# A change to a kernel

A Trainium2 kernel in raw Bass. Each change is traced through the code before it is run; then its result is given, and at the end why.

## The inputs

From the reference program:

~~~python
kernel_name = 'mk_hybrid_d1_jaxref_r8_f1d7cb'
~~~

The reference program's inputs, by name, type and shape:

~~~text
L0_attn_a_hidden_states: float32 [1, 2048, 256]
L0_attn_a_Wq: float32 [256, 384]
L0_attn_a_Wk: float32 [256, 384]
L0_attn_a_Wv: float32 [256, 384]
L0_attn_a_Wa: float32 [256, 6]
L0_attn_a_Wb: float32 [256, 6]
L0_attn_a_Wg: float32 [256, 384]
L0_attn_a_Wo: float32 [384, 256]
L0_attn_a_conv_q: float32 [384, 4]
L0_attn_a_conv_k: float32 [384, 4]
L0_attn_a_conv_v: float32 [384, 4]
L0_attn_a_rms_w: float32 [64]
L0_attn_b_Wq: float32 [256, 256]
L0_attn_b_Wkv: float32 [256, 64]
L0_attn_b_Wk: float32 [64, 256]
L0_attn_b_Wv: float32 [64, 256]
L0_attn_b_Wo: float32 [256, 256]
L0_ffn_gate_up_proj: float32 [8, 352, 256]
L0_ffn_down_proj: float32 [8, 256, 176]
L0_ffn_router_w: float32 [8, 256]
~~~

## The kernel

This version passes the check below. Parts that the changes do not touch are left out, as marked.

~~~python
from contextlib import ExitStack
import numpy as np
import concourse.bass as bass
from concourse import mybir
P = 128
F32 = mybir.dt.float32
F32R = mybir.dt.float32r
BF16 = mybir.dt.bfloat16
I32 = mybir.dt.int32
U32 = mybir.dt.uint32
ALU = mybir.AluOpType
ACT = mybir.ActivationFunctionType
AX = mybir.AxisListType
T, D = 2048, 256
KD = D // P
CH = 512
NCH = T // CH
TPC = CH // P
PAD = 4
EPS = 1e-5
HA, HV, TAPS = 6, 64, 4
# ... lines 22 to 26 left out
HB, HD = 16, 16
# ... lines 28 to 31 left out
STK = 3 * HD
# ... lines 33 to 37 left out
def before(it, k=1, n=1):
    return it * n + k
def build(nc, t, out):
    ctx = ExitStack()
    with ctx:
        def sb(name, shape, dt=F32):
            return ctx.enter_context(nc.sbuf_tensor(name, shape, dt))
# ... lines 45 to 51 left out
        xTh = sb("xTh", [P, KD, PAD + T], F32R)
        xTl = sb("xTl", [P, KD, PAD + T], F32R)
        xn = sb("xn", [P, T // P, D])
# ... lines 55 to 59 left out
        ident = sb("ident_sb", [P, P])
        bank = [ctx.enter_context(nc.psum_tensor(f"bank{i}", [P, 2, CH], F32)) for i in range(4)]
        psY = bank[3]
# ... lines 63 to 67 left out
        class Tail:
            def __init__(self, ph, base=0):
# ... lines 70 to 77 left out
                self.xn_ready = early_sem(f"xn{ph}")
                self.xT_ready = early_sem(f"xT{ph}")
# ... lines 80 to 94 left out
        def tail_xn_dve(dve, tl, it):
            dve.wait_ge(tl.mv_ready, now(it + tl.turn0, TPC, TPC))
            dve.wait_ge(tl.rstd_ready, now(it + tl.turn0))
            dve.wait_ge(tl.xT_ready, before(it + tl.turn0))
# ... lines 99 to 112 left out
        def tail_pe(pe, tl, it):
# ... lines 114 to 117 left out
            last.then_inc(tl.xT_ready, 1)
        def tail_act(act, tl, it):
            act.wait_ge(tl.xT_ready, now(it + tl.turn0))
            act.activation(xTh[:, :, bass.ds(it * CH + tl.base, CH)], psY[:], ACT.Copy).then_inc(tl.xh_ready, 1)
# ... lines 122 to 128 left out
        with nc.Block() as block:
            @block.sync
            def _(sp):
                sp.dma_start(ident[:], t["ident"]).then_inc(consts_in, 16)
# ... lines 133 to 178 left out
        recurrence(nc, ctx, rec_ctx, rec_wts, x, xn, xTh, xTl, yT, psY, bank, tl, credit, tail_stats_dve, tail_xn_dve, tail_split_dve,
                   tail_pool, tail_pe, tail_act, early_sem, ident, minus_half, m)
# ... lines 181 to 185 left out
        common = (x, xn, xTh, xTl, stats, meanvar, vareps, rstd, minus_half, bank, sem)
        with ExitStack() as at_ctx:
            at = AttentionConstants(nc, at_ctx, t, sem)
            experts(nc, m, back, *common, ffn_sems, ident, last=False, at=at)
            attention(nc, at, m, back, *common, ident)
        experts(nc, m, back, *common, ffn_sems, ident, last=True, out=out, stored=stored)
def heads_of_tile(u):
    return [p // 32 if u == 0 else 4 + (p % 64) // 32 for p in range(P)]
def recurrence_weights(nc, ctx, prep, t, sem):
    def sb(name, shape, dt=F32):
        return ctx.enter_context(nc.sbuf_tensor(name, shape, dt))
# ... lines 197 to 231 left out
    def load(sp):
        for dst, src in loads:
            sp.dma_start(dst, src).then_inc(a_in, 16)
# ... lines 235 to 272 left out
def recurrence(nc, octx, ctx, wts, x, xn, xTh, xTl, yT, psY, bank, tl, credit, tail_stats_dve, tail_xn_dve, tail_split_dve,
               tail_pool, tail_pe, tail_act, osem, ident, minus_half, m):
    wfh, wfl, wvh, wvl, wgh, wgl, woh, wol, wabh, wabl, sel, selr, headsum, convv, rmsw, sscale = wts
    with ctx:
        def sb(name, shape, dt=F32):
            return ctx.enter_context(nc.sbuf_tensor(name, shape, dt))
# ... lines 279 to 330 left out
        ROUTED_AT = NCH // 2
        SENT_AHEAD = 12
        with nc.Block() as block:
            @block.tensor
            def _(pe):
# ... lines 336 to 409 left out
                def project_out(it):
                    pe.wait_ge(ol_ready, now(it))
                    pe.wait_ge(tl.xl_ready, before(it + tl.turn0))
                    for i in range(TPC):
                        n = 0
                        for g in range(GT):
                            for oo, ww in ((oh, woh), (ol, woh), (oh, wol)):
                                last = pe.matmul(yT[:, i * D:(i + 1) * D], oo[:, g, i * P:(i + 1) * P], ww[:, g],
                                                 start=n == 0, stop=n == 3 * GT - 1)
                                n += 1
                    last.then_inc(tl.y_ready, 1)
# ... lines 421 to 465 left out
            def _(act):
# ... lines 467 to 472 left out
                def values_out(it):
                    act.wait_ge(halo_done, before(it))
                    for i in range(VT):
                        act.wait_ge(vg_ready, now(it, i + 1, NVG))
                        act.activation(vraw[:, i, PAD:PAD + CH], psV[:, i % 2], ACT.Copy).then_inc(vg_out, 1)
# ... lines 478 to 524 left out
            def _(dve):
# ... lines 526 to 543 left out
                def taps(it, j):
                    for i in range(VT):
                        src = vraw[:, i, PAD - TAPS + 1 + j:PAD - TAPS + 1 + j + CH]
# ... lines 547 to 651 left out
class Routed:
    def __init__(self, nc, octx, t, sem):
        def sb(name, shape, dt=F32):
            return octx.enter_context(nc.sbuf_tensor("f_" + name, shape, dt))
# ... lines 656 to 667 left out
        self.both = sb("both", [P, NE, TH], BF16)
# ... lines 669 to 692 left out
        self.xn_done, self.xT_done, self.xh_done, self.xl_done = sem("f_xn"), sem("f_xT"), sem("f_xh"), sem("f_xl")
    def load(self, sp, t):
# ... lines 695 to 701 left out
        for h in range(2):
            sp.dma_start(self.xs[h].rearrange("(t p) d -> p t d", p=P),
                         self.zero[:].unsqueeze(1).broadcast_to([P, SLOT_TILES, D])).then_inc(self.filled, 16)
# ... lines 705 to 740 left out
def pe_ranks(pe, m, turn, h, dst):
# ... lines 742 to 744 left out
    pe.matmul(dst[:, NE * NTH:2 * NE * NTH], m.ones[:], chosen, start=True, stop=True).then_inc(m.pre_ready, 1)
# ... lines 746 to 867 left out
def dve_unit_norm(dve, m, xn, meanvar, rstd, xblk, c):
    dve.wait_ge(m.rstd_done, c + 1)
    dve.tensor_scalar(xn[:, c], xblk(c), meanvar[:, 0, 0:1], rstd[:, 0:1], ALU.subtract, ALU.mult).then_inc(m.xn_done, 1)
def pe_unit_transposed(pe, m, xn, ident, psZ, c, users=1):
    pe.wait_ge(m.xn_done, c + 1)
    if c >= users:
        pe.wait_ge(m.xl_done, c - users + 1)
    for k in range(KD):
        mm = pe.transpose(psZ[:, k * P:(k + 1) * P], xn[:, c, k * P:(k + 1) * P], ident[:])
    mm.then_inc(m.xT_done, 1)
def act_unit_high(act, m, xTh, psZ, c):
    act.wait_ge(m.xT_done, c + 1)
    act.activation(xTh[:, :, c * P:(c + 1) * P], psZ[:, 0:D].rearrange("p (k c) -> p k c", k=KD), ACT.Copy).then_inc(m.xh_done, 1)
def dve_unit_low(dve, m, xTh, xTl, psZ, c):
    dve.wait_ge(m.xh_done, c + 1)
    dve.tensor_tensor(xTl[:, :, c * P:(c + 1) * P], psZ[:, 0:D].rearrange("p (k c) -> p k c", k=KD),
                      xTh[:, :, c * P:(c + 1) * P].bitcast(F32), ALU.subtract).then_inc(m.xl_done, 1)
def experts(nc, m, back, x, xn, xTh, xTl, stats, meanvar, vareps, rstd, minus_half, bank, osem, sems, ident, last,
# ... lines 886 to 896 left out
    with ctx:
        def sb(name, shape, dt=F32):
            return ctx.enter_context(nc.sbuf_tensor(f"f{turn + 1}_{name}", shape, dt))
# ... lines 900 to 908 left out
        psG, psH, psY = bank[0], bank[1], bank[2]
# ... lines 910 to 927 left out
        with nc.Block() as block:
# ... lines 929 to 1042 left out
            def _(act):
                def x_out(j):
# ... lines 1045 to 1048 left out
                    act.activation(xt[:, g % 2], psX[:, 0:D], ACT.Copy).then_inc(xt_done, 1)
# ... lines 1050 to 1055 left out
                def y_copy(j):
# ... lines 1057 to 1060 left out
                    act.activation(yout[:, g % YB], psY[:, g % 2, 0:D], ACT.Copy).then_inc(y_done, 1)
# ... lines 1062 to 1182 left out
class AttentionConstants:
    names = ("bkv", "bq", "bk", "bv", "bo")
    def __init__(self, nc, ctx, t, osem):
        def sb(name, shape, dt=F32):
            return ctx.enter_context(nc.sbuf_tensor("b_" + name, shape, dt))
# ... lines 1188 to 1190 left out
        self.src = t
# ... lines 1192 to 1198 left out
        self.QS, self.KS = sb("QS", [P, HB // 2, 6 * P], F32R), sb("KS", [P, HB // 2, 6 * P], F32R)
# ... lines 1200 to 1207 left out
    def load(self, sp):
        for n in self.names[:-1]:
            src = self.src[n].rearrange("(k p) m -> p k m", p=P) if n in ("bq", "bkv") else self.src[n]
            sp.dma_start(self.raw[n], src).then_inc(self.w_in[n], 16)
        sp.dma_start(self.maskf[:], self.src["bmask"]).then_inc(self.mask_in, 16)
        sp.dma_start(self.later[:], self.src["blater"]).then_inc(self.mask_in, 16)
    def load_last(self, sp):
        sp.wait_ge(self.wl_done, 2)
        sp.dma_start(self.raw["bo"], self.src["bo"].rearrange("(k p) m -> p k m", p=P)).then_inc(self.w_in["bo"], 16)
    def weight_high(self, act, i):
        n = self.names[i]
        act.wait_ge(self.w_in[n], 16)
        act.activation(self.wh[n][:], self.raw[n], ACT.Copy).then_inc(self.wh_done, 1)
# ... lines 1221 to 1224 left out
    def constants(self, dve, ident):
        dve.wait_ge(self.mask_in, 32)
        dve.tensor_copy(self.maskT[:], self.maskf[:]).then_inc(self.masks_done, 1)
        dve.tensor_copy(self.eye[:], ident[:]).then_inc(self.masks_done, 1)
        dve.tensor_copy(self.eye8[:], ident[:, 0:PERSIST].unsqueeze(1).broadcast_to([P, HB // 2, PERSIST])).then_inc(self.masks_done, 1)
    def pads(self, pool):
        for rows in (slice(32, 64), slice(96, 128)):
            pool.memset(self.KS[rows].bitcast(F32), 1.0).then_inc(self.k_pads, 1)
        for rows in (slice(32, 64), slice(96, 128)):
            pool.memset(self.QS[rows].bitcast(F32), 0.0).then_inc(self.q_pads, 1)
        pool.wait_ge(self.k_pads, 2)
        pool.wait_ge(self.q_pads, 2)
def attention(nc, at, routing, back, x, xn, xTh, xTl, stats, meanvar, vareps, rstd, minus_half, bank, sem, ident):
    NB = T // P
    NHC = NB // 2
    RING = 6
    SLOTS = HB // 2
    NQUAD = SLOTS // 2
    HV1 = HD + 1
    CG = 32
    SCALE = HD ** -0.5
    LEAD = 2
    ctx = ExitStack()
    with ctx:
        def sb(name, shape, dt=F32):
            return ctx.enter_context(nc.sbuf_tensor("b_" + name, shape, dt))
        wh, wl, maskT, eye, eye8, later, QS, KS = at.wh, at.wl, at.maskT, at.eye, at.eye8, at.later, at.QS, at.KS
# ... lines 1252 to 1254 left out
        kh, kl = sb("kh", [P, KD, 2 * P], F32R), sb("kl", [P, KD, 2 * P], F32R)
        KP = sb("KP", [P, SLOTS, 2 * PERSIST], F32R)
        KPT = sb("KPT", [P, SLOTS, 2 * PERSIST])
# ... lines 1258 to 1264 stand in the diff
        nm = sb("nm", [P, 2, HB])
        nmT = sb("nmT", [HB, 2, P], F32R)
        rinv = sb("rinv", [P, HB])
        on = sb("on", [P, D])
        oTh, oTl = sb("oTh", [P, KD, P], F32R), sb("oTl", [P, KD, P], F32R)
# ... lines 1270 to 1275 stand in the diff
        v_ones, kp_zero, vp_zero = sem("b_v_ones"), sem("b_kp_zero"), sem("b_vp_zero")
        kp_done, vp_in = sem("b_kp"), sem("b_vp_in")
        lat_ready, lath_done, latl_done = sem("b_lat"), sem("b_lath"), sem("b_latl")
        q_ready, qh_done, ql_done = sem("b_q"), sem("b_qh"), sem("b_ql")
        k_ready, kh_done, kl_done = sem("b_k"), sem("b_kh"), sem("b_kl")
        v_ready, v_done = sem("b_v"), sem("b_vdone")
        q_in, k_in = [sem("b_q_in0"), sem("b_q_in1")], [sem("b_k_in0"), sem("b_k_in1")]
        s_ready, sel_done, m_done = sem("b_s"), sem("b_sel"), sem("b_m")
        sp_ready, sp_done, nm_done = sem("b_sp"), sem("b_spdone"), sem("b_nm")
        mt_ready, nmt_done, nm_in = sem("b_mt"), sem("b_nmt"), [sem("b_nm_in0"), sem("b_nm_in1")]
        t_ready, e_done, kept = sem("b_t"), sem("b_e"), sem("b_kept")
        tp_ready, ep_done = sem("b_tp"), sem("b_ep")
        pp_zero, vp_done, pv_done, ot_done, o_ready = sem("b_pp_zero"), sem("b_vp"), sem("b_pv"), sem("b_ot"), sem("b_o")
        ri_done, on_done = sem("b_ri"), sem("b_on")
        oT_ready, oh_done, ol_done = sem("b_oT"), sem("b_oh"), sem("b_ol")
        y_ready, x_new = sem("b_y"), sem("b_x")
        st_done, mv_done = sem("b_st"), sem("b_mv")
        ve_done, rstd_done = sem("b_ve"), sem("b_rstd")
        xn_done, xT_ready, xh_done, xl_done = sem("b_xn"), sem("b_xT"), sem("b_xh"), sem("b_xl")
        def quad(n, u):
            return NQUAD * n + u
        def halves(n):
            return 96 * (n // 2 + 1)
        def ring(n):
            return slice((n % RING) * P, (n % RING + 1) * P)
        def ring2(hc):
            return slice((2 * hc % RING) * P, (2 * hc % RING + 2) * P)
# ... lines 1303 to 1309 stand in the diff
            for c in range(2):
                period, place = divmod(2 * i + c, 3)
                SEND.setdefault((ROUTED_AT + 2 + period, (0, 0, 2)[place]), []).append((i, c))
        PROJ = {}
# ... lines 1314 to 1321 stand in the diff
        UNIT = {step_of(i - AHEAD): NTH + i for i in range(NTH)}
        UNIT_NORM = {step_of(i - AHEAD + 1): NTH + i for i in range(NTH)}
        UNIT_TURNED = {step_of(i - AHEAD + 2): NTH + i for i in range(NTH)}
        UNIT_LOW = {step_of(i - AHEAD + 3): NTH + i for i in range(NTH)}
        LEAD_IN = [step_of(i) for i in range(-AHEAD, 0)]
        with nc.Block() as block:
            @block.sync
            def _(sp):
                def stack_q(hc):
                    sp.wait_ge(ql_done, hc + 1)
                    if hc == 0:
                        sp.wait_ge(q_pads, 2)
                    if hc >= 3:
                        sp.wait_ge(t_ready, quad(2 * hc - 5, NQUAD))
                    for half in range(2):
                        for blk, src in enumerate((qh, ql, qh)):
                            rows = slice(64 * half + HD * blk, 64 * half + HD * blk + HD)
                            sp.dma_start(QS[rows, :, ring2(hc)].bitcast(F32),
                                         src[64 * half:64 * half + 64].bitcast(F32)).then_inc(q_in[hc % 2], 16)
                def stack_k(hc):
                    sp.wait_ge(kl_done, hc + 1)
                    if hc == 0:
# ... lines 1344 to 1354 stand in the diff
                        row = 64 * half + 3 * HD
                        sp.dma_start(QS[row:row + 1, :, ring(n)].bitcast(F32),
                                     nmT[half * SLOTS:(half + 1) * SLOTS, n % 2].bitcast(F32)).then_inc(nm_in[n % 2], 16)
                stack_q(0)
                stack_k(0)
                sp.wait_ge(v_done, 1)
                sp.wait_ge(vp_zero, 1)
                for i in range(HB // 2):
                    c = i % 4 * CG
                    sp.dma_start(VP[i * PERSIST:(i + 1) * PERSIST, i // 4:NQUAD:2, c:c + HV1],
                                 V[0:PERSIST, 0].rearrange("p (g i) d -> p g i d", g=2)[:, :, i]).then_inc(vp_in, 16)
# ... lines 1366 to 1375 stand in the diff
                for c in range(NTH, NTH + GB - 1):
                    pool_gather(pool, routing, back, 0, c)
                pool.memset(KP[:].bitcast(F32), 0.0).then_inc(kp_zero, 1)
# ... lines 1379 to 1384 left out
                def persistent_keys():
                    pool.wait_ge(routing.rstd_done, NU)
                    pool.wait_ge(k_in[0], 96)
                    for half in range(2):
                        r = 64 * half
                        pool.tensor_copy(KP[r:r + STK, :, half * PERSIST:(half + 1) * PERSIST],
                                         KS[r:r + STK, :, 0:PERSIST]).then_inc(kp_done, 1)
                        pool.tensor_copy(KPT[r:r + STK + 1, :, half * PERSIST:(half + 1) * PERSIST],
                                         KS[r:r + STK + 1, :, 0:PERSIST].bitcast(F32)).then_inc(kp_done, 1)
                    pool.wait_ge(kp_done, 4)
                def rstd_of(b):
                    pool.wait_ge(mv_done, b + 1)
                    if b == 0:
                        pool.wait_ge(routing.xn_done, NU)
                    pool.tensor_scalar(vareps[:, 0:1], meanvar[:, 0, 1:2], EPS, None, ALU.add).then_inc(ve_done, 1)
                    pool.wait_ge(ve_done, b + 1)
                    pool.wait_ge(xn_done, b)
# ... lines 1402 to 1408 stand in the diff
                    pool.affine_select(halves_of[:, :, 1], halves_of[:, :, 1], [[0, 4], [1, P]], ALU.is_ge, 0.0,
                                       base=0, channel_multiplier=-1).then_inc(kept, 1)
                for step in LEAD_IN:
                    unit(UNIT[step])
                for n in range(PERIODS):
                    b = n - LEAD
# ... lines 1415 to 1426 stand in the diff
            def _(pe):
                def project(dst, name, c0, c1, hc):
                    n = 0
                    for k in range(KD):
                        for w, xx in ((wh, xTh), (wl, xTh), (wh, xTl)):
                            mm = pe.matmul(dst, w[name][:, k, c0:c1], xx[:, k, hc * 2 * P:(hc + 1) * 2 * P],
# ... lines 1433 to 1435 left out
                def task(what, hc):
                    if what == "lat":
                        if hc == 0:
# ... lines 1439 to 1446 stand in the diff
                    elif what == "q":
# ... lines 1448 to 1455 stand in the diff
                    elif what == "k":
# ... lines 1457 to 1464 stand in the diff
                                               start=n == 0, stop=n == 2)
                        mm.then_inc(k_ready, 1)
                    else:
# ... lines 1468 to 1475 stand in the diff
                                               start=n == 0, stop=n == 2)
                        mm.then_inc(v_ready, 1)
                def scores(n, u):
                    if u == 0:
                        if n % 2 == 0:
                            pe.wait_ge(q_in[n // 2 % 2], halves(n // 2))
                            pe.wait_ge(k_in[n // 2 % 2], halves(n // 2))
                        if n >= 2:
                            pe.wait_ge(sp_done, n - 1)
                    if n + u > 0:
                        pe.wait_ge(m_done, quad(n, u))
# ... lines 1487 to 1491 left out
                    for i in range(2):
                        for half in range(2):
                            rows = slice(64 * half, 64 * half + STK)
# ... lines 1495 to 1508 left out
                def scores_persist(n):
                    pe.wait_ge(m_done, quad(n, NQUAD))
                    if n == 1:
                        pe.wait_ge(kp_done, 4)
                        pe.matmul(psS[:, 0, 0:2 * P], maskT[:, 1],
                                  eye[:, 0:PERSIST].unsqueeze(1).broadcast_to([P, HB, PERSIST]), start=True, stop=True)
# ... lines 1515 to 1518 left out
                def transposed(b, u):
                    if u == 0:
                        if b == 0:
# ... lines 1522 to 1527 stand in the diff
                        for w in range(2):
                            if b == 0 and w == 0:
                                continue
                            for half in range(2):
                                rows = slice(64 * half, 64 * half + 64)
                                mm = pe.matmul(own_t[:, half, i, w], KS[rows, 2 * u + i, ring(b - 1 + w)],
                                               QS[rows, 2 * u + i, ring(b)], start=True, stop=True)
                    mm.then_inc(t_ready, 1)
                def transposed_persist(b):
                    pe.wait_ge(nm_in[b % 2], 32 * (b // 2 + 1))
                    pe.wait_ge(e_done, quad(b, 0))
# ... lines 1539 to 1547 left out
                def values_persist(b):
                    if b == 0:
                        pe.wait_ge(pp_zero, 1)
                        pe.wait_ge(vp_in, 16 * HB // 2)
# ... lines 1552 to 1559 left out
                def values(b, u):
                    if u == 0 and b % 2 == 0:
                        pe.wait_ge(v_done, b // 2 + 1)
                    pe.wait_ge(kept, quad(b, u + 1))
                    for w in range(2):
                        if b == 0 and w == 0:
                            continue
                        for i in range(2):
                            for half in range(2):
# ... lines 1569 to 1575 stand in the diff
                    pe.wait_ge(ot_done, b + 1)
                    if b == 0:
                        pe.wait_ge(routing.xl_done, NU)
                    else:
                        pe.wait_ge(on_done, b)
                    for u in range(NQUAD):
                        mm = pe.transpose(psX[:, u * P:(u + 1) * P], OT[:, u * P:(u + 1) * P], ident[:])
# ... lines 1583 to 1595 stand in the diff
                        pe.wait_ge(x_new, b)
                    for k in range(KD):
                        mm = pe.transpose(psY[:, k * P:(k + 1) * P], on[:, k * P:(k + 1) * P], ident[:])
                    mm.then_inc(oT_ready, 1)
                def project_out(b):
# ... lines 1601 to 1606 stand in the diff
                            mm = pe.matmul(psY[:, D:2 * D], oo[:, k], w["bo"][:, k], start=n == 0, stop=n == 3 * KD - 1)
                            n += 1
# ... lines 1609 to 1621 stand in the diff
                    pe_unit_transposed(pe, routing, xn, ident, bank[3][:, c % 2], c, users=2)
                for what in ("lat", "q", "k", "v"):
                    task(what, 0)
# ... lines 1625 to 1628 left out
                for n in range(PERIODS):
                    b = n - LEAD
                    for u in range(NSTEP):
                        if n < NB:
                            if u < NQUAD:
                                scores(n, u)
                            elif n >= 1:
                                scores_persist(n)
                        if 0 <= b < NB:
                            if (n, u) == (ROUTED_AT, 1):
                                pe.wait_ge(routing.route, routed(1, 0, TAKEN))
                            if (n, u) == (ROUTED_AT + 1, 1):
                                pe.wait_ge(routing.route, routed(1, 0, COPIED))
                            if u > 0:
                                transposed(b, u - 1)
                            elif b >= 1:
                                transposed_persist(b)
                            if (n, u) == (ROUTED_AT, 0):
                                pe.wait_ge(xl_done, NTH)
# ... lines 1648 to 1672 stand in the diff
            @block.scalar
            def _(act):
                def task(what, hc):
                    if what == "lat":
                        act.wait_ge(lat_ready, hc + 1)
                        if hc > 0:
                            act.wait_ge(v_ready, hc)
                        act.activation(lath[:], psJ[0:LAT, 0:2 * P], ACT.Copy).then_inc(lath_done, 1)
                    elif what == "q":
                        act.wait_ge(q_ready, hc + 1)
                        if hc > 0:
                            act.wait_ge(q_in[(hc - 1) % 2], halves(hc - 1))
                        act.activation(qh[:].rearrange("p k c -> p (k c)"), psJ, ACT.Copy).then_inc(qh_done, 1)
                    elif what == "k":
                        act.wait_ge(k_ready, hc + 1)
                        if hc > 0:
                            act.wait_ge(k_in[(hc - 1) % 2], halves(hc - 1))
                        act.activation(kh[:].rearrange("p k c -> p (k c)"), psJ, ACT.Copy).then_inc(kh_done, 1)
                    else:
                        act.wait_ge(v_ready, hc + 1)
                        if hc == 0:
                            act.wait_ge(v_ones, 1)
                        if hc >= 3:
                            act.wait_ge(pv_done, quad(2 * hc - 4, NQUAD))
# ... lines 1697 to 1707 stand in the diff
                    else:
                        ins = act.activation(dst, psT[:], ACT.Exp, scale=SCALE)
                    ins.then_inc(e_done, 1)
                def expo_persist(b):
                    act.wait_ge(tp_ready, b)
                    act.wait_ge(vp_done, b)
                    act.activation(pp[:], psT[:, 0, 0:2 * P], ACT.Exp, scale=SCALE).then_inc(ep_done, 1)
                def values_out(b):
                    act.wait_ge(pv_done, quad(b, NQUAD))
                    if b > 0:
                        act.wait_ge(o_ready, b)
                    act.activation(OT[:], psO, ACT.Copy).then_inc(ot_done, 1)
                def max_out(n):
# ... lines 1721 to 1727 stand in the diff
                        act.wait_ge(y_ready, b)
# ... lines 1729 to 1735 stand in the diff
                    act_unit_high(act, routing, xTh, bank[3][:, c % 2], c)
                for what in ("lat", "q", "k", "v"):
                    task(what, 0)
# ... lines 1739 to 1742 left out
                for n in range(PERIODS):
                    b = n - LEAD
                    for u in range(NSTEP):
                        if 0 <= b < NB:
                            if u > 0:
# ... lines 1748 to 1762 stand in the diff
            @block.vector
            def _(dve):
                def task(what, hc):
                    if what == "lat":
                        dve.wait_ge(lath_done, hc + 1)
                        dve.tensor_tensor(latl[:], psJ[0:LAT, 0:2 * P], lath[:].bitcast(F32), ALU.subtract).then_inc(latl_done, 1)
                    elif what == "q":
                        dve.wait_ge(qh_done, hc + 1)
                        dve.tensor_tensor(ql[:].rearrange("p k c -> p (k c)"), psJ,
                                          qh[:].rearrange("p k c -> p (k c)").bitcast(F32), ALU.subtract).then_inc(ql_done, 1)
                    elif what == "k":
                        dve.wait_ge(kh_done, hc + 1)
                        dve.tensor_tensor(kl[:].rearrange("p k c -> p (k c)"), psJ,
                                          kh[:].rearrange("p k c -> p (k c)").bitcast(F32), ALU.subtract).then_inc(kl_done, 1)
                def maxima(n, u):
                    dve.wait_ge(s_ready, quad(n, u) + 1)
                    if n > 0:
# ... lines 1780 to 1782 left out
                        dve.wait_ge(sel_done, quad(n - 1, u) + 1)
                    dve.tensor_reduce(m[:, :, 2 * u:2 * u + 2], own_s[:, :, :, 1], AX.X, ALU.max).then_inc(m_done, 1)
                def maxima_persist(n):
                    if n >= 2:
                        dve.wait_ge(mt_ready, n - 1)
                    if n == 0:
                        dve.wait_ge(m_done, quad(0, NQUAD))
                        dve.tensor_scalar(nm[:, 0], m[:].rearrange("p h s -> p (h s)"), -1.0, None, ALU.mult).then_inc(nm_done, 1)
# ... lines 1791 to 1796 left out
                    dve.scalar_tensor_tensor(nm[:, n % 2], m[:].rearrange("p h s -> p (h s)"), -1.0,
                                             mp[:].rearrange("p h s -> p (h s)"), ALU.mult, ALU.min).then_inc(nm_done, 1)
                def normalize(b):
# ... lines 1800 to 1802 left out
                    dve.reciprocal(rinv[:], o_heads[:, :, HD]).then_inc(ri_done, 1)
                    dve.wait_ge(ri_done, b + 1)
                    dve.tensor_tensor(on[:].rearrange("p (h d) -> p h d", d=HD), o_heads[:, :, 0:HD],
                                      rinv[:].unsqueeze(2).broadcast_to([P, HB, HD]), ALU.mult).then_inc(on_done, 1)
                def out_low(b):
                    dve.wait_ge(oh_done, b + 1)
                    dve.tensor_tensor(oTl[:].rearrange("p k c -> p (k c)"), psY[:, 0:D],
                                      oTh[:].rearrange("p k c -> p (k c)").bitcast(F32), ALU.subtract).then_inc(ol_done, 1)
                def add_and_stats(b):
                    dve.wait_ge(y_ready, b + 1)
                    dve.tensor_tensor(xblk(b), psY[:, D:2 * D], xblk(b), ALU.add).then_inc(x_new, 1)
                    dve.wait_ge(x_new, b + 1)
# ... lines 1815 to 1819 left out
                def tail_norm(b):
                    dve.wait_ge(rstd_done, b + 1)
                    if b > 0:
                        dve.wait_ge(xT_ready, b)
                    dve.tensor_scalar(xn[:, b, :], xblk(b), meanvar[:, 0, 0:1], rstd[:, 0:1], ALU.subtract, ALU.mult)\
# ... lines 1825 to 1831 stand in the diff
                for r in range(YB):
                    dve.wait_ge(routing.y_out[r], 16 * uses(tile_no(0, NG), r, YB))
                dve.memset(VP[:], 0.0).then_inc(vp_zero, 1)
                dve.memset(pp[:], 0.0).then_inc(pp_zero, 1)
                first = Routing(dve, routing, 1, 0)
                def unit(step):
                    if step in UNIT_LOW:
                        c = UNIT_LOW[step]
                        dve_unit_low(dve, routing, xTh, xTl, bank[3][:, c % 2], c)
                    if step in UNIT_NORM:
                        dve_unit_norm(dve, routing, xn, meanvar, rstd, xblk, UNIT_NORM[step])
# ... lines 1843 to 1847 left out
                for n in range(PERIODS):
                    b = n - LEAD
                    for u in range(NSTEP):
                        if n < NB:
                            if u < NQUAD:
# ... lines 1853 to 1860 stand in the diff
                            first.compare_equal()
                        if (n, u) == (ROUTED_AT, 3):
                            first.compare()
                        if (n, u) == (ROUTED_AT + 1, 0):
                            first.take_counts(psT[:, 1])
                        if (n, u) == (ROUTED_AT + 1, 1):
                            first.experts()
                        if (n, u) == (ROUTED_AT + 1, 3):
# ... lines 1869 to 1885 stand in the diff
def attention_inputs(a):
    g = lambda n: np.asarray(a["L0_attn_b_" + n])
    r, c = np.arange(P)[:, None], np.arange(P)[None, :]
    mask = np.stack([np.where(r > c, 0.0, MASKED), np.where(r <= c, 0.0, MASKED)], 1)
    order = np.arange(D).reshape(D // 64, 4, HD).transpose(0, 2, 1).reshape(-1)
    heads = [g_ * 8 + half * 4 + j for j in range(4) for g_ in range(2) for half in range(2)]
    byslot = np.concatenate([np.arange(h * HD, (h + 1) * HD) for h in heads])
# ... lines 1893 to 1906 left out
~~~

## The check

Each version is built for the chip and then run in the instruction-level simulator with its race detector on. The run must end, and the outputs must be finite and agree with the reference within bounds. A version can fail by a data race, a semaphore race, a deadlock, NaN or inf, wrong values, a read of memory that it has not written, or a refusal by the build. The simulator fills memory that was never written with NaN and refuses most reads of bytes that still belong to an earlier tile. The race detector takes semaphore waits and drains, with what follows from them, as order. Queue order serves between TensorE's matmuls and transposes, except in the row-tile case below; on another engine it does not order a compute instruction's write after an earlier compute instruction's read, whatever the distance. It also counts as data races, when nothing orders them, two engines on one PSUM bank and 32-partition quadrant, reads included; two matmuls from different row tiles of one tiling mode into one bank and quadrant; and two Pool instructions in which different Q7 cores both read or both write the same 16 partitions, the cores being counted from each operand's start partition. A wait on an engine's compute instruction covers its earlier compute instructions. Most reads of SBUF or PSUM bytes last written under another tensor's name are refused, padding included.

## Change 1, to the kernel above

~~~diff
--- before.py
+++ after.py
@@ -1258,7 +1258,7 @@
         V = sb("V", [P, RING, HB, HV1])
         VP = sb("VP", [P, NQUAD, 4 * CG])
         OT = sb("OT", [P, NQUAD * P])
-        prob = sb("prob", [P, 2, 2, 2 * 2 * P])
+        prob = sb("prob", [P, 3, 2, 2 * 2 * P])
         pp = sb("pp", [P, 2 * P])
         m = sb("m", [P, 2, SLOTS])
         mp = sb("mp", [P, 2, SLOTS])
@@ -1270,6 +1270,7 @@
         psS, psT = bank[0], bank[1]
         psO, psJ = bank[2][:, 0], bank[2][:, 1]
         psY, psX = bank[3][:, 0], bank[3][:, 1]
+        psM = psT[0:HB, 1, 3 * P:4 * P]
         own_s = psS[:].rearrange("p h (i w k) -> p h i w k", i=2, w=2)
         own_t = psT[:].rearrange("p h (i w k) -> p h i w k", i=2, w=2)
         o_heads = psX.rearrange("p (h s) -> p h s", s=CG)
@@ -1303,7 +1304,8 @@
         def xblk(b):
             return x[:, b * D:(b + 1) * D]
         NSTEP = NQUAD + 1
-        PERIODS = NB + 4
+        PERIODS = NB + 5
+        RP = 3
         ROUTED_AT = NTH + LEAD + 2
         SEND = {}
         for i in range(NTH):
@@ -1314,8 +1316,9 @@
         for hc in range(1, NHC):
             PROJ[2 * hc - 2, 0] = ("lat", hc)
             PROJ[2 * hc - 2, 2] = ("q", hc)
-            PROJ[2 * hc - 2, 4] = ("k", hc)
+            PROJ[2 * hc - 1, 0] = ("k", hc)
             PROJ[2 * hc - 1, 2] = ("v", hc)
+        LOW_PART = {(n, u + (what == "q")): (what, hc) for (n, u), (what, hc) in PROJ.items()}
         def step_of(s):
             return s // NSTEP, s % NSTEP
         AHEAD = 4
@@ -1344,11 +1347,10 @@
                         sp.wait_ge(k_pads, 2)
                     if hc >= 3:
                         sp.wait_ge(t_ready, quad(2 * hc - 4, NQUAD))
-                    for half in range(2):
-                        for blk, src in enumerate((kh, kh, kl)):
-                            rows = slice(64 * half + HD * blk, 64 * half + HD * blk + HD)
-                            sp.dma_start(KS[rows, :, ring2(hc)].bitcast(F32),
-                                         src[64 * half:64 * half + 64].bitcast(F32)).then_inc(k_in[hc % 2], 16)
+                    for half, blk in ((0, 0), (0, 1), (0, 2), (1, 0), (1, 1), (1, 2))[:6 if hc == 0 else 4]:
+                        rows = slice(64 * half + HD * blk, 64 * half + HD * blk + HD)
+                        sp.dma_start(KS[rows, :, ring2(hc)].bitcast(F32),
+                                     (kh, kh, kl)[blk][64 * half:64 * half + 64].bitcast(F32)).then_inc(k_in[hc % 2], 16)
                 def max_rows(n):
                     sp.wait_ge(nmt_done, n + 1)
                     for half in range(2):
@@ -1366,10 +1368,11 @@
                 for n in range(PERIODS):
                     if 0 <= n - 1 < NB:
                         max_rows(n - 1)
-                    hc = n // 2 + 1
-                    if hc < NHC and n % 2 == 0:
-                        stack_q(hc)
-                        stack_k(hc)
+                    if n // 2 + 1 < NHC:
+                        if n % 2 == 0:
+                            stack_q(n // 2 + 1)
+                        else:
+                            stack_k(n // 2 + 1)
             @block.gpsimd
             def _(pool):
                 pool.memset(V[:], 1.0).then_inc(v_ones, 1)
@@ -1402,7 +1405,7 @@
                     pool.tensor_tensor(rstd[:, 0:1], vareps[:, 0:1], minus_half[:, 0:1], ALU.pow).then_inc(rstd_done, 1)
                 def keep(b, u):
                     pool.wait_ge(e_done, quad(b, u + 1))
-                    halves_of = prob[:, quad(b, u) % 2].rearrange("p h (i w k) -> p (h i) w k", i=2, w=2)
+                    halves_of = prob[:, quad(b, u) % RP].rearrange("p h (i w k) -> p (h i) w k", i=2, w=2)
                     if b > 0:
                         pool.affine_select(halves_of[:, :, 0], halves_of[:, :, 0], [[0, 4], [-1, P]], ALU.is_gt, 0.0,
                                            base=0, channel_multiplier=1)
@@ -1415,12 +1418,12 @@
                     for u in range(NSTEP):
                         if (n, u) == (1, 0):
                             persistent_keys()
+                        if u == 3 and 0 <= n - 4 < NB:
+                            rstd_of(n - 4)
                         if 0 <= b < NB and u >= 1:
                             keep(b, u - 1)
                         for i, c in SEND.get((n, u), ()):
                             pool_scatter(pool, routing, xn, 1, 0, i, c)
-                        if u == 1 and 0 <= n - 4 < NB:
-                            rstd_of(n - 4)
                         if (n, u) in UNIT:
                             unit(UNIT[n, u])
             @block.tensor
@@ -1439,8 +1442,6 @@
                             pe.wait_ge(wl_done, 1)
                         else:
                             pe.wait_ge(v_done, hc)
-                        if 2 * hc - 2 >= 5:
-                            pe.wait_ge(xl_done, 2 * hc - 6)
                         if hc == NHC // 2:
                             pe.wait_ge(routing.xl_done, NU)
                         project(psJ[0:LAT, 0:2 * P], "bkv", 0, LAT, hc).then_inc(lat_ready, 1)
@@ -1448,8 +1449,6 @@
                         if hc == 0:
                             pe.wait_ge(wl_done, 2)
                         pe.wait_ge(latl_done, hc + 1)
-                        if hc >= 2:
-                            pe.wait_ge(nmt_done, 2 * hc - 2)
                         for g in range(KD):
                             mm = project(psJ[:, g * 2 * P:(g + 1) * 2 * P], "bq", g * P, (g + 1) * P, hc)
                         mm.then_inc(q_ready, 1)
@@ -1457,8 +1456,6 @@
                         if hc == 0:
                             pe.wait_ge(wl_done, 3)
                         pe.wait_ge(ql_done, hc + 1)
-                        if 2 * hc - 2 >= 4:
-                            pe.wait_ge(xl_done, 2 * hc - 5)
                         for g in range(KD):
                             for n, (w, z) in enumerate(((wh, lath), (wl, lath), (wh, latl))):
                                 mm = pe.matmul(psJ[:, g * 2 * P:(g + 1) * 2 * P], w["bk"][:, g * P:(g + 1) * P], z[:],
@@ -1468,8 +1465,6 @@
                         if hc == 0:
                             pe.wait_ge(wl_done, 4)
                         pe.wait_ge(kl_done, hc + 1)
-                        if hc >= 1:
-                            pe.wait_ge(nmt_done, 2 * hc - 1)
                         for j in range(2):
                             for n, (w, z) in enumerate(((wh, lath), (wl, lath), (wh, latl))):
                                 mm = pe.matmul(psJ[:, j * D:(j + 1) * D], z[:, j * P:(j + 1) * P], w["bv"][:],
@@ -1522,6 +1517,7 @@
                             pe.wait_ge(nm_in[0], 32)
                         else:
                             pe.wait_ge(ep_done, b)
+                        pe.wait_ge(nmt_done, min(b + LEAD, NB))
                     else:
                         pe.wait_ge(e_done, quad(b, u))
                     for i in range(2):
@@ -1569,7 +1565,7 @@
                                 j = 2 * i + half
                                 c = (2 * i + w) * P
                                 mm = pe.matmul(psO[CG * j:CG * j + HV1, u * P:(u + 1) * P], V[:, (b - 1 + w) % RING, 4 * u + j],
-                                               prob[:, quad(b, u) % 2, half, c:c + P],
+                                               prob[:, quad(b, u) % RP, half, c:c + P],
                                                start=False, stop=True, skip_group_check=True)
                     mm.then_inc(pv_done, 1)
                 def values_back(b):
@@ -1583,13 +1579,8 @@
                     mm.then_inc(o_ready, 1)
                 def max_transposed(n):
                     pe.wait_ge(nm_done, n + 1)
-                    if n % 2 == 1 and n // 2 + 2 <= NHC - 1:
-                        pe.wait_ge(latl_done, n // 2 + 3)
-                    elif n % 2 == 0 and n // 2 + 1 <= NHC - 1:
-                        pe.wait_ge(kl_done, n // 2 + 2)
-                    elif n >= 4:
-                        pe.wait_ge(xl_done, n - 3)
-                    pe.transpose(psJ[0:HB, 0:P], nm[:, n % 2], ident[:]).then_inc(mt_ready, 1)
+                    pe.wait_ge(e_done, quad(max(n - 1, 0), 0))
+                    pe.transpose(psM, nm[:, n % 2], ident[:]).then_inc(mt_ready, 1)
                 def out_transposed(b):
                     pe.wait_ge(on_done, b + 1)
                     if b > 0:
@@ -1601,6 +1592,8 @@
                     pe.wait_ge(ol_done, b + 1)
                     if b == 0:
                         pe.wait_ge(wl_done, 5)
+                    else:
+                        pe.wait_ge(xl_done, b)
                     n = 0
                     for k in range(KD):
                         for oo, w in ((oTh, wh), (oTl, wh), (oTh, wl)):
@@ -1609,13 +1602,8 @@
                     mm.then_inc(y_ready, 1)
                 def tail_transposed(b):
                     pe.wait_ge(xn_done, b + 1)
-                    hc = (b + 4) // 2 + 1 if b % 2 == 0 else (b + 5) // 2
-                    if hc < NHC:
-                        pe.wait_ge(ql_done if b % 2 == 0 else v_done, hc + 1)
-                    else:
-                        pe.wait_ge(nmt_done, min(b + 4, NB))
                     for k in range(KD):
-                        mm = pe.transpose(psJ[:, k * P:(k + 1) * P], xn[:, b, k * P:(k + 1) * P], ident[:])
+                        mm = pe.transpose(psY[:, D + k * P:D + (k + 1) * P], xn[:, b, k * P:(k + 1) * P], ident[:])
                     mm.then_inc(xT_ready, 1)
                 def unit_turned(step):
                     c = UNIT_TURNED[step]
@@ -1648,25 +1636,25 @@
                                 pe_logits(pe, routing, xTh, xTl, 0, psT[:, 1])
                             if (n, u) == (ROUTED_AT + 1, 0):
                                 pe_ranks(pe, routing, 1, 0, psT[:, 1])
-                        if u == 1 and 0 <= b < NB:
+                        if u == 0 and 0 <= n - 1 < NB:
+                            max_transposed(n - 1)
+                        if u == 0 and (n, u) in PROJ:
+                            task(*PROJ[n, u])
+                        if u < 2 and 0 <= b - 1 < NB:
+                            values(b - 1, 2 + u)
+                        if u >= 3 and 0 <= b < NB:
+                            values(b, u - 3)
+                        if u == 1 and 0 <= n - 4 < NB:
+                            project_out(n - 4)
+                        if u == 2 and 0 <= b < NB:
                             values_persist(b)
-                        if u >= 2 and 0 <= b < NB:
-                            values(b, u - 2)
-                        if u == 0 and 0 <= b - 1 < NB:
-                            values(b - 1, NQUAD - 1)
-                            if b >= 2:
-                                project_out(b - 2)
-                        if u == 0 and b - 1 == NB:
-                            project_out(b - 2)
-                        if u == 1 and 0 <= n - 3 < NB:
+                        if u == 2 and (n, u) in PROJ:
+                            task(*PROJ[n, u])
+                        if u == 3 and 0 <= n - 3 < NB:
                             values_back(n - 3)
-                        if (n, u) in PROJ:
-                            task(*PROJ[n, u])
-                        if u == 1 and 0 <= n - 1 < NB:
-                            max_transposed(n - 1)
-                        if u == 3 and 0 <= n - 3 < NB:
+                        if u == 4 and 0 <= n - 3 < NB:
                             out_transposed(n - 3)
-                        if u == 3 and 0 <= n - 4 < NB:
+                        if u == 4 and 0 <= n - 4 < NB:
                             tail_transposed(n - 4)
                         if (n, u) in UNIT_TURNED:
                             unit_turned((n, u))
@@ -1697,11 +1685,18 @@
                         r = 2 * hc % RING
                         act.activation(V[:, r:r + 2, :, 0:HD],
                                        psJ.rearrange("p (j h d) -> p j h d", j=2, d=HD), ACT.Copy).then_inc(v_done, 1)
+                def stack_k(hc, blk):
+                    act.wait_ge(kl_done, hc + 1)
+                    if hc >= 3:
+                        act.wait_ge(t_ready, quad(2 * hc - 4, NQUAD))
+                    rows = slice(64 + HD * blk, 64 + HD * blk + HD)
+                    act.dma_start(KS[rows, :, ring2(hc)].bitcast(F32),
+                                  (kh, kh, kl)[blk][64:128].bitcast(F32)).then_inc(k_in[hc % 2], 16)
                 def expo(b, u):
                     act.wait_ge(t_ready, quad(b, u) + 1)
-                    if quad(b, u) >= 2:
-                        act.wait_ge(pv_done, quad(b, u) - 1)
-                    dst = prob[:, quad(b, u) % 2]
+                    if quad(b, u) >= RP:
+                        act.wait_ge(pv_done, quad(b, u) - RP + 1)
+                    dst = prob[:, quad(b, u) % RP]
                     if b == 0:
                         ins = act.activation(dst.rearrange("p h (i w k) -> p h i w k", i=2, w=2)[:, :, :, 1],
                                              own_t[:, :, :, 1], ACT.Exp, scale=SCALE)
@@ -1721,7 +1716,7 @@
                     act.wait_ge(mt_ready, n + 1)
                     if n >= 2:
                         act.wait_ge(nm_in[n % 2], 32 * (n // 2))
-                    act.activation(nmT[:, n % 2], psJ[0:HB, 0:P], ACT.Copy).then_inc(nmt_done, 1)
+                    act.activation(nmT[:, n % 2], psM, ACT.Copy).then_inc(nmt_done, 1)
                 def out_high(b):
                     act.wait_ge(oT_ready, b + 1)
                     if b > 0:
@@ -1729,7 +1724,7 @@
                     act.activation(oTh[:].rearrange("p k c -> p (k c)"), psY[:, 0:D], ACT.Copy).then_inc(oh_done, 1)
                 def tail_high(b):
                     act.wait_ge(xT_ready, b + 1)
-                    act.activation(xTh[:, :, b * P:(b + 1) * P], psJ[:, 0:D].rearrange("p (k c) -> p k c", k=KD), ACT.Copy)\
+                    act.activation(xTh[:, :, b * P:(b + 1) * P], psY[:, D:2 * D].rearrange("p (k c) -> p k c", k=KD), ACT.Copy)\
                        .then_inc(xh_done, 1)
                 def unit_high(step):
                     c = UNIT_TURNED[step]
@@ -1748,15 +1743,17 @@
                                 expo(b, u - 1)
                             elif b >= 1:
                                 expo_persist(b)
-                        if u == 0 and 0 <= b - 1 < NB:
+                        if u == 1 and 0 <= b - 1 < NB:
                             values_out(b - 1)
+                        if u == 0 and 0 <= n - 1 < NB:
+                            max_out(n - 1)
                         if (n, u) in PROJ:
                             task(*PROJ[n, u])
-                        if u == 1 and 0 <= n - 1 < NB:
-                            max_out(n - 1)
-                        if u == 3 and 0 <= n - 3 < NB:
+                        if n % 2 == 1 and u in (1, 2) and n // 2 + 1 < NHC:
+                            stack_k(n // 2 + 1, u)
+                        if u == 4 and 0 <= n - 3 < NB:
                             out_high(n - 3)
-                        if u == 3 and 0 <= n - 4 < NB:
+                        if u == 4 and 0 <= n - 4 < NB:
                             tail_high(n - 4)
                         if (n, u) in UNIT_TURNED:
                             unit_high((n, u))
@@ -1825,7 +1822,7 @@
                        .then_inc(xn_done, 1)
                 def tail_low(b):
                     dve.wait_ge(xh_done, b + 1)
-                    dve.tensor_tensor(xTl[:, :, b * P:(b + 1) * P], psJ[:, 0:D].rearrange("p (k c) -> p k c", k=KD),
+                    dve.tensor_tensor(xTl[:, :, b * P:(b + 1) * P], psY[:, D:2 * D].rearrange("p (k c) -> p k c", k=KD),
                                       xTh[:, :, b * P:(b + 1) * P].bitcast(F32), ALU.subtract).then_inc(xl_done, 1)
                 for what in ("lat", "q", "k"):
                     task(what, 0)
@@ -1853,8 +1850,12 @@
                                 maxima(n, u)
                             else:
                                 maxima_persist(n)
-                        if (n, u) in PROJ:
-                            task(*PROJ[n, u])
+                        if u == 0 and 0 <= n - 4 < NB:
+                            out_low(n - 4)
+                        if u == 0 and 0 <= n - 5 < NB:
+                            tail_low(n - 5)
+                        if (n, u) in LOW_PART:
+                            task(*LOW_PART[n, u])
                         if (n, u) == (ROUTED_AT, 0):
                             first.take(psT[:, 1])
                         if (n, u) == (ROUTED_AT, 1):
@@ -1869,17 +1870,13 @@
                             first.slots()
                         if (n, u) == (ROUTED_AT + 2, 0):
                             first.difference()
-                        if u == 1 and 0 <= n - 4 < NB:
+                        if u == 2 and 0 <= n - 4 < NB:
                             add_and_stats(n - 4)
-                        if u == 2:
+                        if u == 3:
                             if 0 <= n - 3 < NB:
                                 normalize(n - 3)
                             if 0 <= n - 4 < NB:
                                 tail_norm(n - 4)
-                        if u == 3 and 0 <= n - 4 < NB:
-                            tail_low(n - 4)
-                        if u == 4 and 0 <= n - 3 < NB:
-                            out_low(n - 3)
                         if (n, u) == (ROUTED_AT, 4):
                             first.choose()
                         unit((n, u))
~~~

### Trace

1. The hunks, in order.
- `prob` gets 3 slots; `RP = 3`; `PERIODS = NB + 5` (21).
- `psM` is new: `psT[:, 1]`, partitions 0..15, columns 384..511.
- `PROJ` moves "k" to step (2hc-1, 0); `LOW_PART` delays the DVE "q" part one step.
- SP `stack_k` issues 4 DMAs for hc > 0, at odd n; a new ACT `stack_k` issues the other 2 on `k_in`.
- Pool: `keep` indexes `% RP`; `rstd_of` moves to u == 3.
- PE tasks lose `xl_done` and `nmt_done` waits; `transposed` gains `nmt_done`.
- `max_transposed` and `max_out` use `psM`; the tail transposes use `psY[:, D:2 * D]`; `project_out` gains `xl_done`.
- The PE, ACT and DVE schedules are reordered.

2. Counts: NB = 16, NHC = 8, NQUAD = 4, NSTEP = 5, b = n - 2. Each `bank[i]` is [128, 2, 512] fp32, so `psT[:, 1]`, `psY`, `psX`, `psO` and `psJ` are one 2 KiB bank each. `prob` grows by 2·512·4 = 4096 bytes per partition; the SBUF total cannot be formed from the printed lines.

3. Does the psM write collide with readers of `psT[:, 1]`? `max_transposed(n-1)` runs at (n, 0) and waits `e_done >= quad(n-2, 0)`. At n = 5 that is 12, all expos of blocks 0..2, the last being `expo(2, 3)` at (4, 4). `expo_persist` reads `psT[:, 0]` only, another bank. The next writer, `transposed(b, 0)` at (n, 1), waits `nmt_done >= min(b + 2, 16)`: 5 at n = 5, given by `max_out(4)` at (5, 0). At n = 2 the value is 2; at n = 17 it is 16, from (16, 0). Reader and writer are fenced both ways.

4. Is the previous `max_out` finished before the next psM write? For n >= 3 the `nmt_done` wait of step 3 precedes it on PE. For n = 2: `max_out(0)` at (1, 0) precedes ACT `task("k", 1)`, giving `kh_done` 2, then `kl_done` 2, awaited by PE `task("v", 1)` at (1, 2). That chain orders it.

5. The routing also uses `psT[:, 1]` at (ROUTED_AT, 0) and the period after: `pe_logits` and `pe_ranks` write it, DVE `first.take` and `take_counts` read it, while PE now writes psM and ACT reads it in the same step. Quadrant 0 of one bank is shared, and the Trainium skill, "PSUM — Partial Sum Buffer", counts two engines there as a collision even at disjoint columns. On DVE, `maxima_persist(n-1)` at (n-1, 4) gives `nm_done`; `maxima(n, 0)` needs only `scores(n, 0)`, issued before `max_transposed`. `max_transposed` waits `nm_done` and `e_done`, neither of which follows `first.take`. The bodies of `take`, `take_counts` and `pe_logits` are left out, so their waits cannot be traced. The order between `take` and `max_transposed`/`max_out` stays open.

6. psY, first accesses. `out_transposed(b)` at (b+3, 4) writes `psY[:, 0:D]`; `tail_transposed(b-1)` follows directly and writes `psY[:, D:2D]`. ACT at the same step runs `out_high(b)`, which waits `oT_ready >= b + 1` and `y_ready >= b`, then reads `psY[:, 0:D]`. Does anything keep that read apart from the PE tail write?

7. Numbers: n = 4, u = 4. PE issues `out_transposed(1)`, raising `oT_ready` to 2, then `tail_transposed(0)` after `pe.wait_ge(xn_done, 1)`. That is its only wait; the old `ql_done`/`v_done`/`nmt_done` waits are gone and no `oh_done` wait is added. `xn_done` 1 comes from `tail_norm(0)` at DVE (4, 3), which depends on `rstd_of(0)` and not on ACT's (4, 4) work. ACT `out_high(1)` waits `oT_ready >= 2` and `y_ready >= 1` (`project_out(0)` at (4, 1)); both hold before the tail transpose. `xT_ready` is awaited only by `tail_high(0)`, after `out_high(1)` in ACT order. Lines 1727 and before are printed in the diff as `act.wait_ge(oT_ready, b + 1)`, `if b > 0:`, then the `y_ready` wait, so nothing is hidden. PE writes bank `psY`, all four quadrants, while ACT reads the same bank with no order either way. The unseen lines of `out_transposed` precede the `oT_ready` increment and cannot order a later instruction against `out_high`. This is a bank conflict between two engines, repeated for n = 4..18.

8. The same bank one step later. DVE at (5, 0) runs `out_low(1)` after `oh_done >= 2` and reads `psY[:, 0:D]`. ACT `tail_high(0)` reads `psY[:, D:2D]` right after `out_high(1)`. `out_low(1)` waits `xh_done` nowhere; `tail_low(0)` with that wait comes after it. Before it, `maxima(5, 0)` waits `s_ready` and `sel_done`, whose producers are partly left out. `scores(5, 0)` on PE follows `tail_transposed(0)` but has no printed wait on ACT (4, 4). A read-against-read conflict is likely here too, later than step 7.

9. Overwrite of `psY[:, D:2D]` by the tail: `add_and_stats(b)` read it at (n, 2) on DVE before `tail_norm(b)`, and `xn_done` covers it. `project_out(b)` waits `xl_done >= b` and `ol_done >= b + 1`: for b = 1 at (5, 1), both come from DVE (5, 0). These byte-level hazards close.

10. psJ without the removed waits. "lat" waits `v_done`, "q" `latl_done`, "k" `ql_done`, "v" `kl_done`; the last readers of each task are covered, and the max and tail users have left this bank. For hc = 1: lat (0, 0), q (0, 2), DVE q at (0, 3), k (1, 0), v (1, 2). No cycle appears.

11. `k_in` counts. hc = 0: 6 × 16 = 96. hc = 1: SP 4 plus ACT blk 1 and 2 of half 1, 96 on `k_in[1]`, matching `halves(1)`. hc = 2 reaches 192 on `k_in[0]`; its DMAs follow `kl_done` 3, after ACT waited `k_in[1]` 96. ACT's `t_ready` wait for hc = 3 is `quad(2, 4)` = 12, reached at (4, 4), before (5, 1). `scores(2, 0)` needs `k_in[1]` 96, issued in period 1. Rows 64..111 are all written.

12. `prob` ring. `expo` of quad q waits `pv_done >= q - 2`. Block 1 quad 4 at (3, 1) needs 2: `values(0, 0)` and `values(0, 1)` at (2, 3), (2, 4). Quad 5 at (3, 2) needs 3, from (3, 0). Quad 7 at (3, 4) needs 5, from `values(1, 0)` at (3, 3), whose `kept` 5 follows `expo(1, 0)`. `values_persist(b)` at u == 2 follows `values_out(b-1)` at u == 1 in schedule; its waits are left out. No deadlock shows.

13. Weighing. Step 7 is an unordered PE write and ACT read on bank `psY`, present on every schedule and first met at n = 4, u = 4. Step 8 comes after it, and the open routing question of step 5 falls at a period whose number depends on the unprinted NTH and would be the same kind of fault. Space cannot be summed; no deadlock was found. The forecast is that the race detector reports a PSUM bank conflict between `tail_transposed(0)` and `out_high(1)`.

Verdict before the run: it fails with a data race (chance of passing: 7 in 100).

### Result

The version failed with a data race.

~~~text
PsumBankConflict: PSUM bank conflict (core 0): Activation READ(bank3) and the earlier PE WRITE(bank3) both use PSUM bank 6, partitions 0-31, and nothing orders them: the earlier instruction is PE instruction #1607 and engine Activation is only synchronized with PE instructions through #1605.
Prior Instruction I-6261 :  PE Matmult out=[dt.float32@bank3_set+384:[[1024, 128], [1, 128]]] in=[dt.float32@ident_sb_set:[[128, 128], [1, 128]], dt.float32@xn_set+128:[[4096, 128], [1, 128]]] start_tensor_calc=True stop_tensor_calc=True is_transpose=True tile_size=(128, 128) tile_position=(0, 0)  update:S[b_xT]++1
Current Instruction I-8467 : ACT Activation wait:S[b_y]>=1 out=[dt.float32r@b_oTh_set:[[256, 128], [1, 256]]] in=[dt.float32@bank3_set:[[1024, 128], [1, 256]], 0, 1, 0] func=ActivationFunctionType.Copy  update:S[b_oh]++1
~~~

## Trying a fix

Step 7 found it: Activation instruction I-8467, `out_high(1)` with S[b_y]>=1, reads `psY` in bank 6 while PE instruction #1607, the S[b_xT] transpose of `tail_transposed(0)`, is covered only through #1605. `oh_done` must hold the PE write back, and step 8's `out_low` needs `xh_done`. For step 5's routing question, TAKEN and COPIED go before `max_transposed`.

~~~diff
--- before.py
+++ after.py
@@ -1603,4 +1603,5 @@
                 def tail_transposed(b):
                     pe.wait_ge(xn_done, b + 1)
+                    pe.wait_ge(oh_done, min(b + 2, NB))
                     for k in range(KD):
                         mm = pe.transpose(psY[:, D + k * P:D + (k + 1) * P], xn[:, b, k * P:(k + 1) * P], ident[:])
@@ -1624,8 +1625,4 @@
                                 scores_persist(n)
                         if 0 <= b < NB:
-                            if (n, u) == (ROUTED_AT, 1):
-                                pe.wait_ge(routing.route, routed(1, 0, TAKEN))
-                            if (n, u) == (ROUTED_AT + 1, 1):
-                                pe.wait_ge(routing.route, routed(1, 0, COPIED))
                             if u > 0:
                                 transposed(b, u - 1)
@@ -1635,6 +1632,8 @@
                                 pe.wait_ge(xl_done, NTH)
                                 pe_logits(pe, routing, xTh, xTl, 0, psT[:, 1])
+                                pe.wait_ge(routing.route, routed(1, 0, TAKEN))
                             if (n, u) == (ROUTED_AT + 1, 0):
                                 pe_ranks(pe, routing, 1, 0, psT[:, 1])
+                                pe.wait_ge(routing.route, routed(1, 0, COPIED))
                         if u == 0 and 0 <= n - 1 < NB:
                             max_transposed(n - 1)
@@ -1804,4 +1803,6 @@
                 def out_low(b):
                     dve.wait_ge(oh_done, b + 1)
+                    if b > 0:
+                        dve.wait_ge(xh_done, b)
                     dve.tensor_tensor(oTl[:].rearrange("p k c -> p (k c)"), psY[:, 0:D],
                                       oTh[:].rearrange("p k c -> p (k c)").bitcast(F32), ALU.subtract).then_inc(ol_done, 1)
@@ -1855,14 +1856,14 @@
                         if u == 0 and 0 <= n - 5 < NB:
                             tail_low(n - 5)
+                        if (n, u) == (ROUTED_AT, 0):
+                            first.take(psT[:, 1])
+                        if (n, u) == (ROUTED_AT + 1, 0):
+                            first.take_counts(psT[:, 1])
                         if (n, u) in LOW_PART:
                             task(*LOW_PART[n, u])
-                        if (n, u) == (ROUTED_AT, 0):
-                            first.take(psT[:, 1])
                         if (n, u) == (ROUTED_AT, 1):
                             first.compare_equal()
                         if (n, u) == (ROUTED_AT, 3):
                             first.compare()
-                        if (n, u) == (ROUTED_AT + 1, 0):
-                            first.take_counts(psT[:, 1])
                         if (n, u) == (ROUTED_AT + 1, 1):
                             first.experts()
~~~

`out_high(b + 1)` now ends before the tail transpose, and `out_low(b + 1)` follows `tail_high(b)`. The new deadlock risk is routing: PE waits for `take` and `take_counts` before its projection task, so DVE runs them before `LOW_PART`, which needs that task. Both producers precede the waits in printed order. Left-out waits in routing and `values_persist` are the main doubt; the printed counts close, and no tensor grows. Chance of passing: 77 in 100.

The patched version passed the check.

The pass confirms that the order in the patched version suffices in the simulator; it was not run on a chip. The patch cures the reported conflict. PE now waits for `take` and `take_counts` before its projection task and `values`, in two periods. The routing edits rest on the left-out bodies of both, assuming that TAKEN and COPIED cover their reads; step 5 had left that question open. No hunk was run alone.

## Why change 1 failed

The check counts two engines with no order between them on one PSUM bank and 32-partition quadrant as a race, even where the columns are disjoint. Before the change `tail_transposed` wrote `psJ`, a bank apart from the one that `out_high` and `out_low` read as `psY[:, 0:D]`.

A chip would be harmed when the accesses overlap: the Trainium skill, "PSUM — Partial Sum Buffer", reports `PSUM_COLLISION`, status 1004 and mostly wrong reads, even at disjoint columns.

The trace in hindsight. Step 7 decided it; its range n = 4..18 recounts correctly. Its mention of "unseen lines of `out_transposed`" is false: that function is printed whole, with waits on `on_done` and `x_new` only. Its "`xT_ready` is awaited only by `tail_high(0)`" is false too: `tail_norm(1)` on DVE waits `xT_ready >= 1` at (5, 3). That wait holds back neither the PE write nor the ACT read, so the conclusion stands.

Step 5 says more than the print shows in "`maxima(n, 0)` needs only `scores(n, 0)`": a wait on `sel_done` at `quad(n - 1, u) + 1` is printed too, and what raises `sel_done` is left out.

Steps 5, 8 and 12 rested on left-out lines. The failing run settles neither step 5 nor step 8. The patched version lacks step 8's conflict, since `out_low` waits `xh_done >= b`, and it puts PE's TAKEN and COPIED waits ahead of `max_transposed`. Step 8's was likely a real fault; each alone was not run. The pass settles the space doubt of step 2.

To carry over. When a PSUM user moves into free columns of a bank already in use, list every access to that bank. For each pair on different engines that shares a 32-partition quadrant, find an order through waits, direct or by a chain, reads against reads included, and not only between accesses to the same bytes.
